# A change to a kernel

A Trainium2 kernel in raw Bass. Each change is traced through the code before it is run; then its result is given, and at the end why.

## The inputs

From the reference program:

~~~python
kernel_name = 'mk_vit_tower_d2_tok_img768_r4_b35e6d'
~~~

The reference program's inputs, by name, type and shape:

~~~text
x: float32 [16, 96, 96, 3]
L0_tok_W_proj: float32 [768, 192]
L0_tok_b_proj: float32 [192]
L0_tok_cls_token: float32 [1, 1, 192]
L0_tok_pos_embedding: float32 [37, 192]
L0_attn_ln1_g: float32 [192]
L0_attn_ln1_b: float32 [192]
L0_attn_Wq: float32 [192, 192]
L0_attn_bq: float32 [192]
L0_attn_Wk: float32 [192, 16]
L0_attn_bk: float32 [16]
L0_attn_Wv: float32 [192, 16]
L0_attn_bv: float32 [16]
L0_attn_ln2_g: float32 [192]
L0_attn_ln2_b: float32 [192]
L0_attn_Wg: float32 [192, 8]
L0_attn_bg: float32 [8]
L0_attn_W1: float32 [8, 192, 768]
L0_attn_b1: float32 [8, 768]
L0_attn_W2: float32 [8, 768, 192]
L0_attn_b2: float32 [8, 192]
L0_ffn_w1: float32 [192, 96]
L0_ffn_b1: float32 [96]
L0_ffn_w2: float32 [96, 8]
L0_ffn_b2: float32 [8]
L0_ffn_down_w: float32 [8, 192, 256]
L0_ffn_down_b: float32 [8, 256]
L0_ffn_up_w: float32 [8, 256, 192]
L0_ffn_gamma: float32 [192]
L0_ffn_beta: float32 [192]
L1_attn_w_qkv: float32 [192, 576]
L1_attn_w_proj: float32 [192, 192]
L1_attn_b_proj: float32 [192]
L1_attn_temperature: float32 [12, 1, 1]
L1_ffn_slots: float32 [64, 192]
L1_ffn_scale: float32 [64]
L1_ffn_fc1_weight: float32 [64, 192, 768]
L1_ffn_fc1_bias: float32 [64, 768]
L1_ffn_fc2_weight: float32 [64, 768, 192]
L1_ffn_fc2_bias: float32 [64, 192]
L1_ffn_norm_weight: float32 [192]
~~~

## The kernel

This version passes the check below. Parts that the changes do not touch are left out, as marked.

~~~python
from contextlib import ExitStack
import numpy as np
import concourse.bass as bass
from concourse import mybir
F32 = mybir.dt.float32
I32 = mybir.dt.int32
ALU = mybir.AluOpType
ACT = mybir.ActivationFunctionType
X = mybir.AxisListType.X
B, IMG, PATCH, CH = 16, 96, 16, 3
D = 192
KH = D // 2
S = (IMG // PATCH) ** 2 + 1
NTOK = B * S
IPT = 3
TR = IPT * S
TT = -(-B // IPT)
NPAD = TR * TT
LAST = NTOK - (TT - 1) * TR
NH = NTOK // 2
HEADS, HD = 12, 16
HH = HEADS // 2
HW = HH * S
NE = 8
FF = 768
FT = FF // 128
DZ = 256
ZT = DZ // 128
SLOTS = 64
# ... lines 30 to 36 left out
LN_EPS = 1e-5
RT = 128
NRT = (NTOK + NE * (RT - 1)) // RT
LEVELS = -(-NTOK // RT)
CONSTS = {}
# ... lines 42 to 49 left out
def constant_table():
    c = np.zeros((128, NCONST), np.float32)
    def put(name, a):
        lo, hi = CONSTS[name]
# ... lines 54 to 62 left out
    cos, sin = np.cos(ang), np.sin(ang)
# ... lines 64 to 78 left out
def bcast(ap, axis, n):
    ap = ap.unsqueeze(axis)
    shape = list(ap.shape)
    shape[axis] = n
    return ap.broadcast_to(shape)
def vit_tower(nc, w, consts, out):
    with ExitStack() as ctx:
        def sb(name, shape, dtype=F32):
            return ctx.enter_context(nc.sbuf_tensor(name, shape, dtype))
        sems = {}
        def sem(name):
            if name not in sems:
                sems[name] = ctx.enter_context(nc.semaphore(name))
            return sems[name]
        ps = ctx.enter_context(nc.psum_tensor("ps", [128, 8, 512], F32))
# ... lines 94 to 99 left out
        def carve(which, parts, n):
            lo = at[which]
            at[which] = lo + n
            assert at[which] <= QP * 3 * FF
            return (wa, wb)[which][0:parts, lo:lo + n]
# ... lines 105 to 107 left out
        downr = carve(0, KH, 2 * 2 * DZ).rearrange("p (u k f) -> p u k f", u=2, k=2)
        upr = carve(0, 128, 2 * ZT * D).rearrange("p (u j d) -> p u j d", u=2, j=ZT)
# ... lines 110 to 117 left out
        ob = carve(1, 128, 2 * D).rearrange("p (u d) -> p u d", u=2)
        at[1] = 0
        hT = carve(1, 128, (ZT + 1) * NPAD).rearrange("p (m n) -> p m n", m=ZT + 1)
        ohT = carve(1, 128, NPAD)
        xs = carve(1, RT, 2 * D).rearrange("p (u d) -> p u d", u=2)
        xk = carve(1, KH + 1, 2 * 2 * RT).rearrange("p (u k n) -> p u k n", u=2, k=2)
        hs = carve(1, RT, 2 * FF).rearrange("p (u f) -> p u f", u=2)
# ... lines 125 to 130 stand in the diff
        ntile = carve(1, TR, 3 * NE).rearrange("p (n e) -> p n e", n=3)
        below = carve(1, TR, NE * NE).rearrange("p (a b) -> p a b", a=NE)
        owner = carve(1, 1, NRT * NE).rearrange("p (t e) -> p t e", t=NRT)
# ... lines 134 to 140 stand in the diff
            lo, hi = CONSTS[name]
            return cst[0:parts, lo:hi]
        ident = const("ident")
        h = sb("h", [TR, TT, D])
# ... lines 145 to 151 stand in the diff
        nw = sb("nw", [TR, D])
        st = sb("st", [TR, TT, 6])
        mv = sb("mv", [TR, TT, 2])
        rs = sb("rs", [TR, 8])
        ve = sb("ve", [TR, 8])
        rs2 = sb("rs2", [TR, 8])
        rs3 = sb("rs3", [TR, 8])
        m6 = sb("m6", [TR, 4, TT])
        sst = sb("sst", [SLOTS, 12])
        place = sb("place", [TR, TT], I32)
        tile_expert = sb("tile_expert", [1, NRT], I32)
        xsorted = nc.dram_tensor("xsorted", (NRT * RT, D), F32).ap()
# ... lines 164 to 176 stand in the diff
                v = v.rearrange(f"p ({' '.join(names)}) -> p {' '.join(names)}", **dict(zip(names, dims)))
            return v
        posr = share(TR, D)
        addr = share(TR, D)
# ... lines 181 to 188 stand in the diff
        b2pad = share(128, D)
        w1s = share(KH, 2, KH)
# ... lines 191 to 193 left out
        downb = share(128, 2, ZT)
        gamma = share(TR, D)
        beta = share(TR, D)
        wqkv1 = share(KH, 2, 3 * D)
        wpr1 = share(KH, 2, D)
# ... lines 199 to 206 stand in the diff
        den = share(128, 2, HEADS)
        lg = share(TR, TT, NE)
# ... lines 209 to 212 left out
        used[0] = 0
# ... lines 214 to 217 left out
        hid = share(128, FF)
# ... lines 219 to 222 left out
        mxd = share(SLOTS, 2, B)
        mxc = share(TR, 2, TT)
        disp = cmT[0:SLOTS, :]
        def load(eng, dst, src, name):
            eng.dma_start(dst, src).then_inc(sem(name), 16)
# ... lines 228 to 238 left out
        N_TOK, N_ATT0, N_SMALL = 10, 6, 23
# ... lines 240 to 242 left out
        def w2_load(sp, u, e):
# ... lines 244 to 252 stand in the diff
        def fc2_load(sp, u, q, g):
            for s in (2 * q, 2 * q + 1):
                load(sp, fc2[:, u, s * FT * D:(s + 1) * FT * D], fc2d[g, s], f"ld_fc2_{u}_{q}")
# ... lines 256 to 275 left out
        def emb_out(m, n):
            return xT[:, m, 0:NTOK].rearrange("p (b s) -> p b s", s=S)[:, :, 1:S]\
# ... lines 278 to 280 left out
        def hid_out(k, par):
# ... lines 282 to 290 stand in the diff
        @block.sync
        def _(sp):
# ... lines 293 to 324 left out
            ):
                load(sp, dst, src, "ld_small")
# ... lines 327 to 330 left out
            for u in range(2):
# ... lines 332 to 338 stand in the diff
                fc1_load(sp, 0, q, 0)
# ... lines 340 to 363 left out
                load(sp, ysorted[(NRT - 2 + u) * RT:(NRT - 1 + u) * RT], ys[:, u], f"st_sorted_{u}")
# ... lines 365 to 372 stand in the diff
            replicate_v(sp)
            gather_heads(sp)
            for u in range(2):
                sp.wait_ge(sem(f"gather{u}"), 16 * PAIRS)
            for q in range(QP):
                fc2_load(sp, 1, q, 1)
            with sp.Fori(0, NG // 2 - 1) as g2:
# ... lines 380 to 391 left out
            rows = out.rearrange("b s d -> (b s) d")
# ... lines 393 to 405 left out
        def _(pe):
            idn = ident
            def mm(o, l, r, start=True, stop=True, **k):
                return pe.matmul(o, l, r, start=start, stop=stop, **k)
            def to_features(name, src):
                for j in range(TT // 2):
                    for i in range(2):
                        tt = 2 * j + i
                        pe.wait_ge(sem("rows"), TT * NORM[name] + tt + 1)
                        for c in range(2):
                            ins = pe.transpose(ps[0:KH, j, 256 * c + TR * i:256 * c + TR * i + TR],
                                               src[:, tt, KH * c:KH * c + KH], idn[0:TR, 0:TR])
                    ins.then_inc(sem("tp"), 1)
            def attention():
                def scores(j):
                    pe.wait_ge(sem("kblk"), j + 1)
                    if j >= 3:
                        pe.wait_ge(sem("s_read"), j - 2)
                    for c in range(2):
                        for i in range(2):
                            b = 2 * j + i
# ... lines 427 to 437 stand in the diff
                    for g in range(4):
# ... lines 439 to 444 stand in the diff
                        pe.wait_ge(sem("o_ready"), j - 1)
                    for g in range(4):
                        for i in range(2):
                            n = (64, S)[i]
                            ins = mm(ps[64 * i:64 * i + n, 5 + j % 2, 51 * g:51 * g + 51],
# ... lines 450 to 455 stand in the diff
                for v in range(2):
# ... lines 457 to 467 left out
                if k >= 1:
                    embed(pe, mm, k - 1)
            embed(pe, mm, KT - 1)
            pe.wait_ge(sem("emb_cols"), 4)
            for j in range(TT // 2):
                for i in range(2):
                    for c in range(2):
# ... lines 475 to 495 stand in the diff
                for k in range(2):
                    ins = mm(ps[0:TR, 6, NE * tt:NE * tt + NE], xT[:, k, TR * tt:TR * tt + TR], wg0[:, k, :],
# ... lines 498 to 501 left out
            mm(ps[0:TR, 5, 0:(TT + 1) * NE], before, oh[:].rearrange("p t e -> p (t e)"), True, False,
# ... lines 503 to 520 left out
            def tile_pair(p, last):
                for u in range(2):
# ... lines 523 to 525 left out
                    for n in range(2):
                        for k in range(2):
                            rows = KH + 1 - k
# ... lines 529 to 555 left out
            to_features("ffn", a)
            pe.wait_ge(sem("cols"), 3 * TURN["ffn"] + 3)
            for n in range(2):
                for k in range(2):
                    ins = mm(ps[0:KH, 6 + n, 0:NH], w1s[:, k, :], xT[:, k, NH * n:NH * n + NH], k == 0, k == 1)
            ins.then_inc(sem("router_mm"), 1)
            pe.wait_ge(sem("router_h"), 2)
# ... lines 563 to 580 stand in the diff
                        if tt >= 2:
                            pe.wait_ge(sem("ffn_y"), e * TT + tt)
# ... lines 583 to 591 stand in the diff
                for k in range(2):
                    ins = mm(ps[0:TR, 4 + tt // 2, D * (tt % 2):D * (tt % 2) + D], xT[:, k, TR * tt:TR * tt + TR],
# ... lines 594 to 608 left out
            for u in range(2):
                pe.wait_ge(sem(f"gather{u}"), 16 * PAIRS)
# ... lines 611 to 616 left out
            pe.wait_ge(sem("cols"), 3 * TURN["proj"] + 3)
            for tt in range(TT):
                for k in range(2):
                    ins = mm(ps[0:TR, 5 + tt // 2, D * (tt % 2):D * (tt % 2) + D], xT[:, k, TR * tt:TR * tt + TR],
# ... lines 621 to 623 left out
            to_features("tok", t)
            pe.wait_ge(sem("cols"), 3 * TURN["tok"] + 3)
# ... lines 626 to 637 stand in the diff
                ins = pe.transpose(ps[0:TR, 6, SLOTS * tt:SLOTS * tt + SLOTS], disp[:, TR * tt:TR * tt + TR],
                                   idn[0:SLOTS, 0:SLOTS])
# ... lines 640 to 655 left out
            with pe.Fori(0, NG // 2) as g2:
                for u in range(2):
# ... lines 658 to 662 left out
                    for q in range(QP):
                        pe.wait_ge(sem(f"ld_fc1_{u}_{q}"), g2 * 16 + 16)
# ... lines 665 to 676 left out
                    pe.wait_ge(sem("hid"), g * 2 + 2)
# ... lines 678 to 684 left out
                    for q in range(QP):
                        pe.wait_ge(sem(f"ld_fc2_{u}_{q}"), g2 * 32 + 32)
# ... lines 687 to 704 left out
                self.eng.wait_ge(self.sem, self.n)
# ... lines 706 to 720 stand in the diff
                                      ALU.subtract, ALU.mult).then_inc(sem("rows"), 1)
                dve.wait_ge(sem("rows"), TT * NORM[name] + TT)
            def attention():
                def before(j):
                    dve.wait_ge(sem("s_mm"), j + 1)
                    v = ps[:, j % 3, 0:HEADS * S].rearrange("p (h n) -> p h n", h=HEADS)
                    o = sc[:, j % 3, :].rearrange("p (h n) -> p h n", h=HEADS)
# ... lines 728 to 732 left out
                    dve.tensor_tensor(o, o, bcast(mx[:, j % 2, :], 2, S), ALU.subtract).then_inc(sem("s_sub"), 1)
                def after(j):
                    dve.wait_ge(sem("o_mm"), j + 1)
                    v = ps[0:101, 5 + j % 2, 0:204].rearrange("p (h d) -> p h d", h=HEADS)
                    step(dve.reciprocal(den[0:101, j % 2, :], v[:, :, HD:HD + 1].rearrange("p h o -> p (h o)")))
                    if j >= 2:
                        dve.wait_ge(sem(f"gather{j % 2}"), 32 * (j // 2))
                    dve.tensor_tensor(ob[0:101, j % 2, :].rearrange("p (h d) -> p h d", h=HEADS), v[:, :, 0:HD],
# ... lines 741 to 750 stand in the diff
            def first_max(src, mask):
                step(dve.tensor_reduce(m6[:, 0, :], src[:], X, ALU.max))
                step(dve.tensor_tensor(mask, src[:], bcast(m6[:, 0, :], 2, NE), ALU.is_equal))
                step(dve.tensor_tensor(key[:], mask, bcast(const("rev", TR), 1, TT), ALU.mult))
                step(dve.tensor_reduce(m6[:, 0, :], key[:], X, ALU.max))
                step(dve.tensor_tensor(mask, key[:], bcast(m6[:, 0, :], 2, NE), ALU.is_equal))
# ... lines 757 to 772 left out
            for j in range(TT // 2):
                dve.wait_ge(sem("emb_tp"), j + 1)
                ins = dve.tensor_tensor(h[:, 2 * j:2 * j + 2, :],
# ... lines 776 to 781 stand in the diff
            step(dve.tensor_tensor(sst[:, 8:9], sst[:, 6:7], sst[:, 6:7], ALU.mult))
# ... lines 783 to 799 stand in the diff
                    dve.wait_ge(sem("ld_att0"), 16 * N_ATT0)
                dve.tensor_tensor(qkv[:, 2 * j:2 * j + 2, :],
                                  ps[0:TR, 3 + j, 0:448].rearrange("p (i d) -> p i d", i=2),
                                  bcast(bqkv0[:], 1, 2), ALU.add).then_inc(sem("qkv0"), 1)
# ... lines 804 to 823 stand in the diff
            dve.wait_ge(sem("s0_exp"), 1)
            step(dve.tensor_scalar(s0[:, 1], s0[:, 0], float(HEADS), None, ALU.mult))
            step(dve.reciprocal(s0[:, 1], s0[:, 1]))
            step(dve.scalar_tensor_tensor(out=s0[:, 0], in0=s0[:, 0], scalar=float(HEADS), in1=s0[:, 1],
                                          op0=ALU.mult, op1=ALU.mult))
# ... lines 829 to 834 stand in the diff
            first_max(lg, oh1)
            dve.tensor_scalar(oh[:, TT - 1, :], oh[:, TT - 1, :], const("valid", TR), None, ALU.mult)\
# ... lines 837 to 839 left out
            step(dve.tensor_tensor(count, bcast(total, 2, LEVELS), bcast(const("level", TR), 1, NE), ALU.is_gt))
            step(dve.tensor_reduce(ntile[:, 0, :], count, X, ALU.add))
# ... lines 842 to 858 left out
            dve.tensor_copy(ohT[0:NE, 4 * TR:NPAD], ps[0:NE, 3, 0:2 * TR]).then_inc(sem("ohT"), 1)
# ... lines 860 to 873 left out
            def experts(name, gates):
                with dve.Fori(0, NE // 2) as e2:
                    for u in range(2):
# ... lines 877 to 881 left out
                        for tt in range(TT):
                            dve.wait_ge(sem(f"{name}_y_mm"), e * TT + (tt + 1))
                            dve.scalar_tensor_tensor(out=a[:, tt, :], in0=ps[0:TR, 4 + tt % 2, 0:D],
                                                     scalar=gcol[:, u, tt:tt + 1], in1=a[:, tt, :],
# ... lines 886 to 894 stand in the diff
            step(dve.tensor_reduce(m6[:, 0, :], lg[:], X, ALU.max))
            dve.tensor_tensor(lg[:], lg[:], bcast(m6[:, 0, :], 2, NE), ALU.subtract).then_inc(sem("router_sub"), 1)
            dve.wait_ge(sem("router_exp"), 1)
            step(dve.tensor_reduce(m6[:, 0, :], lg[:], X, ALU.add))
            step(dve.reciprocal(m6[:, 1, :], m6[:, 0, :]))
            step(dve.tensor_tensor(lg[:], lg[:], bcast(m6[:, 1, :], 2, NE), ALU.mult))
# ... lines 901 to 912 left out
            dve.tensor_tensor(gate[:], oh1, bcast(m6[:, 1, :], 2, NE), ALU.mult).then_inc(sem("ffn_y"), 1)
            step(dve.tensor_tensor(h[:], h[:], bcast(beta[:], 1, TT), ALU.add))
            experts("ffn", gate)
            stats(a).then_inc(sem("var"), 1)
            dve.wait_ge(sem("var"), VARIANCE["u"] + 1)
# ... lines 918 to 921 left out
            dve.wait_ge(sem("rstd"), ROOT["u"] + 1)
# ... lines 923 to 933 left out
            for j in range(TT // 2):
                dve.wait_ge(sem("proj_mm"), j + 1)
                ins = dve.tensor_tensor(h[:, 2 * j:2 * j + 2, :], h[:, 2 * j:2 * j + 2, :],
                                        ps[0:TR, 5 + j, 0:2 * D].rearrange("p (i d) -> p i d", i=2), ALU.add)
            step(ins)
            stats(h).then_inc(sem("var"), 1)
            dve.wait_ge(sem("var"), VARIANCE["tok0"] + 1)
            for tt in range(TT):
                dve.scalar_tensor_tensor(out=a[:, tt, :], in0=h[:, tt, :], scalar=mv[:, tt, 0:1], in1=nw[:],
# ... lines 943 to 948 stand in the diff
            dve.wait_ge(sem("rows"), TT * NORM["tok"] + TT)
            dve.wait_ge(sem("squares"), TT)
# ... lines 951 to 961 stand in the diff
                ins = dve.tensor_tensor(by_image(disp[:, NH * n:NH * n + NH]), by_image(ps[0:SLOTS, 4 + n, 0:NH]),
                                        bcast(mxd[:, 0, 8 * n:8 * n + 8], 2, S), ALU.subtract)
            ins.then_inc(sem("disp_sub"), 1)
            dve.wait_ge(sem("comb_mm"), 1)
            cps = ps[0:TR, 3, 0:TT * SLOTS].rearrange("p (t s) -> p t s", t=TT)
            step(dve.tensor_reduce(mxc[:, 0, :], cps, X, ALU.max))
            dve.tensor_tensor(comb[:], cps, bcast(mxc[:, 0, :], 2, SLOTS), ALU.subtract).then_inc(sem("comb_sub"), 1)
            dve.wait_ge(sem("disp_exp"), 1)
            dd = by_image(disp[:, 0:NTOK])
            step(dve.tensor_reduce(mxd[:, 0, :], dd, X, ALU.add))
            step(dve.reciprocal(mxd[:, 1, :], mxd[:, 0, :]))
            dve.tensor_tensor(dd, dd, bcast(mxd[:, 1, :], 2, S), ALU.mult).then_inc(sem("disp"), 1)
# ... lines 974 to 976 left out
            dve.tensor_tensor(comb[:], comb[:], bcast(mxc[:, 1, :], 2, SLOTS), ALU.mult).then_inc(sem("comb"), 1)
            dve.wait_ge(sem("disp_tp"), 1)
            dve.tensor_tensor(dmt[:], bcast(ps[0:TR, 6, 0:TT * SLOTS].rearrange("p (t s) -> p t s", t=TT), 2, IPT),
                              bcast(bcast(const("vmask", TR), 1, TT), 3, SLOTS), ALU.mult).then_inc(sem("dm"), 1)
# ... lines 981 to 998 left out
        def _(act):
            def columns(name, affine=None):
                for j in range(TT // 2):
                    act.wait_ge(sem("tp"), 3 * TURN[name] + j + 1)
                    lo, hi = 2 * TR * j, 2 * TR * j + 2 * TR
                    if affine is None:
                        act.activation(xT[:, :, lo:hi], ps[0:KH, j, :].rearrange("p (c n) -> p c n", c=2)[:, :, 0:2 * TR],
                                       ACT.Copy).then_inc(sem("cols"), 1)
# ... lines 1007 to 1010 left out
                    ins.then_inc(sem("cols"), 1)
            def attention():
                def values(j):
                    if j >= 2:
                        act.wait_ge(sem("o_mm"), j - 1)
                    for x in range(IPT):
                        ins = act.activation(
                            vblk[:, j % 2, :, 17 * x:17 * x + HD],
                            vrep[:, 2 * j:2 * j + 2, :].rearrange("p i (g n) -> p (i g) n", g=4)[:, :, HD * x:HD * x + HD],
                            ACT.Identity, scale=const("vmask", TR)[:, x:x + 1])
                    ins.then_inc(sem("vblk"), 1)
                def exps(j):
                    act.wait_ge(sem("s_sub"), j + 1)
                    act.activation(sc[:, j % 3, :], sc[:, j % 3, :], ACT.Exp, scale=HD ** -0.5).then_inc(sem("exp"), 1)
                act.wait_ge(sem("v_ones"), 1)
                act.wait_ge(sem("vrep"), 16 * 9)
                values(0)
# ... lines 1028 to 1041 stand in the diff
                    act.wait_ge(sem("patches_tp"), 2 * (k - 4) + 2)
                act.activation(rows_of(k), xin[:, 2 * k:2 * k + 2].rearrange("p r v c -> p v r c"), ACT.Copy)\
                    .then_inc(sem("patches_rows1"), 1)
                for kk in (k - 1, k):
                    act.wait_ge(sem("patches_tp"), 2 * kk + 2)
                    act.activation(patT[:, kk, 288:576], ps[0:KH, (2 * kk + 1) % 4, 0:288], ACT.Copy)\
# ... lines 1048 to 1050 left out
            for n in range(2):
                act.activation(emb_out(1, n), emb_in(1, n), ACT.Copy).then_inc(sem("emb_cols"), 1)
# ... lines 1053 to 1055 left out
            act.activation(s0[:, 0], s0[:, 0], ACT.Exp, scale=HD ** -0.5).then_inc(sem("s0_exp"), 1)
# ... lines 1057 to 1084 left out
            for n in range(2):
                act.activation(rT[:, NH * n:NH * n + NH], ps[0:KH, 6 + n, 0:NH], ACT.Gelu, bias=b1s[:, 0:1])\
# ... lines 1087 to 1089 left out
            with act.Fori(0, NE // 2) as e2:
                for u in range(2):
                    e = e2 * 2 + u
# ... lines 1093 to 1099 stand in the diff
                act.wait_ge(sem("qk1_mm"), q + 1)
                dst = (qT, kT)[q // 4]
                act.activation(dst[:, q // 2 % 2, NH * (q % 2):NH * (q % 2) + NH], ps[0:KH, q % 4, 0:NH], ACT.Copy)\
# ... lines 1103 to 1105 left out
            for tt in range(TT):
                act.wait_ge(sem("centred"), tt + 1)
# ... lines 1108 to 1113 stand in the diff
            act.activation(comb[:], comb[:], ACT.Exp).then_inc(sem("comb_exp"), 1)
            for c in range(3):
                act.wait_ge(sem("y_mm"), c + 1)
                act.activation(ycmp[64:128, c], ps[64:128, c, :].rearrange("p (b j) -> p j b", b=B), ACT.Copy)\
                    .then_inc(sem("y_copied"), 1)
            with act.Fori(0, NG) as g:
                act.wait_ge(sem("fc1_used"), g + 2)
                for n in range(2):
                    act.activation(hid[:, 384 * n:384 * n + 384], ps[:, n, 0:384], ACT.Gelu).then_inc(sem("hid"), 1)
                act.wait_ge(sem("cm_tp"), g + 2)
                act.activation(cmT[:, 3 * TR:NPAD], ps[:, 4, 0:3 * TR], ACT.Copy).then_inc(sem("cmT"), 1)
                act.wait_ge(sem("hidT_tp"), g * 2 + 2)
                for par in range(2):
                    act.activation(hid_out(1, par), hid_in(1, par), ACT.Copy).then_inc(sem("hidT"), 1)
        @block.gpsimd
        def _(pool):
# ... lines 1130 to 1135 stand in the diff
                if floor:
                    step(ins)
                    ins = pool.tensor_scalar(out_, out_, 1e5, None, ALU.min)
                ins.then_inc(sem("rstd"), 1)
            def keys():
                for j in range(B // 2):
                    if j >= 2:
                        pool.wait_ge(sem("s_mm"), j - 1)
                    for i in range(2):
                        b = 2 * j + i
                        for c in range(2):
                            ins = pool.tensor_tensor(kblk[:, j % 2, c, i, :].rearrange("p (x n) -> p x n", x=HH),
                                                     bcast(kT[:, c, S * b:S * b + S], 1, HH),
                                                     bcast(const("kmask", KH), 2, S), ALU.mult)
                    ins.then_inc(sem("kblk"), 1)
            plus = (LN_EPS, None, ALU.add)
            pool.memset(xT[:], 0.0)
            pool.memset(b2pad[:], 0.0)
            pool.memset(oh[:, TT, :], 0.0)
# ... lines 1155 to 1175 stand in the diff
            pool.wait_ge(sem("place"), 1)
            for tt in range(TT):
# ... lines 1178 to 1182 left out
            for tt in range(TT):
# ... lines 1184 to 1190 stand in the diff
            pool.tensor_copy(vblk[:].rearrange("p u n (x c) -> p (u n) x c", x=IPT)[:, :, :, HD],
# ... lines 1192 to 1206 stand in the diff
            pool.wait_ge(sem("y_copied"), 6)
            with pool.Fori(0, NG // 2) as g2:
# ... lines 1209 to 1230 left out
def kernel(**inputs):
# ... lines 1232 to 1239 left out
    table = constant_table()
# ... lines 1241 to 1246 left out
~~~

## The check

Each version is built for the chip and then run in the instruction-level simulator with its race detector on. The run must end, and the outputs must be finite and agree with the reference within bounds. A version can fail by a data race, a semaphore race, a deadlock, NaN or inf, wrong values, a read of memory that it has not written, or a refusal by the build. The simulator fills memory that was never written with NaN and refuses most reads of bytes that still belong to an earlier tile. The race detector takes semaphore waits and drains, with what follows from them, as order. Queue order serves between TensorE's matmuls and transposes, except in the row-tile case below; on another engine it does not order a compute instruction's write after an earlier compute instruction's read, whatever the distance. It also counts as data races, when nothing orders them, two engines on one PSUM bank and 32-partition quadrant, reads included; two matmuls from different row tiles of one tiling mode into one bank and quadrant; and two Pool instructions in which different Q7 cores both read or both write the same 16 partitions, the cores being counted from each operand's start partition. A wait on an engine's compute instruction covers its earlier compute instructions. Most reads of SBUF or PSUM bytes last written under another tensor's name are refused, padding included.

## Change 1, to the kernel above

~~~diff
--- before.py
+++ after.py
@@ -125,6 +125,7 @@
         hk = carve(1, 128, 2 * FT * RT).rearrange("p (u m n) -> p u m n", u=2, m=FT)
         ys = carve(1, RT, 2 * D).rearrange("p (u d) -> p u d", u=2)
         zeros = carve(1, RT, NRT // 2 * D)
+        krot, ktmp, kq = (carve(1, TR, TT * HD).rearrange("p (t d) -> p t d", t=TT) for _ in range(3))
         order = carve(1, TR, 2 * TR)
         before, ones = order[:, 0:TR], order[:, TR:2 * TR]
         count = carve(1, TR, NE * LEVELS).rearrange("p (e l) -> p e l", e=NE)
@@ -134,7 +135,7 @@
         owned = carve(1, 1, NRT)
         prow = carve(1, TR, TT * NE).rearrange("p (t e) -> p t e", t=TT)
         psum_row = carve(1, TR, TT)
-        zT = hT[:, 0:ZT, :]
+        zT = (hT[:, 0:ZT, :], hs.rearrange("p u f -> p (u f)")[:, 0:ZT * NPAD].rearrange("p (m n) -> p m n", m=ZT))
         rT = hT[0:KH, ZT, :]
         cst = sb("cst", [128, NKEEP])
         def const(name, parts=128):
@@ -145,7 +146,7 @@
         a = sb("a", [TR, TT, D])
         t = sb("t", [TR, TT, D])
         xT = sb("xT", [KH, 2, NPAD])
-        slT = sb("slT", [KH, 2, SLOTS])
+        slT = sb("slT", [KH, 2, 2 * SLOTS])
         slots = sb("slots", [SLOTS, D])
         slsc = sb("slsc", [SLOTS, 1])
         lnv = sb("lnv", [KH, 4, 2])
@@ -164,13 +165,13 @@
         ysorted = nc.dram_tensor("ysorted", (NRT * RT, D), F32).ap()
         fb1 = sb("fb1", [128, 2, FF])
         fb2 = sb("fb2", [128, 2, D])
-        shared = sb("shared", [128, 8416])
+        shared = sb("shared", [128, 8288])
         used = [0]
         def share(parts, *dims):
             n = int(np.prod(dims))
             lo = used[0]
             used[0] += n
-            assert used[0] <= 8416, used[0]
+            assert used[0] <= 8288, used[0]
             v = shared[0:parts, lo:lo + n]
             names = "abcd"[:len(dims)]
             if len(dims) > 1:
@@ -181,8 +182,6 @@
         wqkv0 = share(KH, 2, D + 2 * HD)
         bqkv0 = share(TR, D + 2 * HD)
         qkv = share(TR, TT, D + 2 * HD)
-        krot = share(TR, TT, HD)
-        ktmp = share(TR, TT, HD)
         s0 = share(TR, 2, TT, HEADS)
         wg0 = share(KH, 2, NE)
         bg0 = share(TR, NE)
@@ -199,8 +198,6 @@
         bpr1 = share(TR, D)
         temp = share(128, HEADS)
         dmask = share(128, HEADS, S)
-        rtmp = share(TR, TT, D)
-        used[0] -= TT * D
         sc = share(128, 3, HEADS * S)
         pT = share(TR, 2, 512)
         mx = share(128, 2, HEADS)
@@ -244,9 +241,10 @@
             load(sp, w2r[:, u], w2d[bass.ds(e, 1)].rearrange("o p m d -> p (o m) d"), f"ld_w2_{u}")
         def expert_of(sp, tile):
             return sp.value_load(tile_expert[0:1, bass.ds(tile, 1)], min_val=0, max_val=NE - 1)
-        def ffn_load(sp, u, e):
+        def down_load(sp, u, e):
             load(sp, downr[:, u], downd[e], f"ld_down_{u}")
             load(sp, downb[:, u], downbd[e], f"ld_down_{u}")
+        def up_load(sp, u, e):
             load(sp, upr[:, u], upd[e], f"ld_up_{u}")
         def fc1_load(sp, u, q, g):
             load(sp, fc1[:, u, q * 3 * FF:(q + 1) * 3 * FF], fc1d[g, q], f"ld_fc1_{u}_{q}")
@@ -282,9 +280,10 @@
             return hidT[:, 3 * k:3 * k + 3, par, :].rearrange("p m (q two b) -> p m q two b", q=QP, two=2)[:, :, :, par, :]
         def hid_in(k, par):
             return ps[:, 3 + k, 0:384].rearrange("p (m q two b) -> p m q two b", m=3, q=QP, two=2)[:, :, :, par, :]
-        NORM = {n: i for i, n in enumerate(("in0", "ln1", "ln2", "ffn", "ln3", "tok"))}
-        ROOT = {n: i for i, n in enumerate(("slots", "in0", "ln1", "ln2", "ffn", "u", "ln3", "tok0", "tok"))}
-        VARIANCE = {n: i for i, n in enumerate(("slots", "in0", "ln2", "ffn", "u", "ln3", "tok0"))}
+        NORM = {n: i for i, n in enumerate(("ln1", "ln2", "ffn", "ln3", "tok"))}
+        ROOT = {n: i for i, n in enumerate(("ln1", "in0", "slots", "ln2", "ffn", "u", "ln3", "tok0", "tok"))}
+        VARIANCE = {n: i for i, n in enumerate(("in0", "slots", "ln2", "ffn", "u", "ln3", "tok0"))}
+        VARIANCE["ln1"] = VARIANCE["in0"]
         TURN = {n: i for i, n in enumerate(("ln1", "ln2", "ffn", "ln3", "proj", "tok"))}
         PAIRS = B // 2
         block = ctx.enter_context(nc.Block())
@@ -332,7 +331,8 @@
                 load(sp, xsorted[u * NRT // 2 * RT:(u + 1) * NRT // 2 * RT].rearrange("(k p) d -> p k d", p=RT),
                      zeros.rearrange("p (k d) -> p k d", d=D), f"st_sorted_{u}")
             for u in range(2):
-                ffn_load(sp, u, u)
+                down_load(sp, u, u)
+                up_load(sp, u, u)
             for u in range(2):
                 bias_load(sp, u, u)
             for q in range(QP):
@@ -365,8 +365,10 @@
             with sp.Fori(0, NE // 2 - 1) as e2:
                 for u in range(2):
                     e = e2 * 2 + u
-                    sp.wait_ge(sem("ffn_y_mm"), TT * e + TT)
-                    ffn_load(sp, u, e + 2)
+                    sp.wait_ge(sem("ffn_z"), e * 4 + 4)
+                    down_load(sp, u, e + 2)
+                    sp.wait_ge(sem("ffn_y_mm"), e * TT + TT)
+                    up_load(sp, u, e + 2)
             sp.wait_ge(sem("ffn_y_mm"), TT * NE)
             for q in range(QP):
                 fc1_load(sp, 1, q, 1)
@@ -427,11 +429,7 @@
                             ins = mm(ps[64 * i:64 * i + 64, j % 3, HW * c:HW * c + HW],
                                      qT[:, c, S * b:S * b + 64], kblk[:, j % 2, c, i, :])
                     ins.then_inc(sem("s_mm"), 1)
-                scores(0)
-                scores(1)
-                for j in range(PAIRS):
-                    if j + 2 < PAIRS:
-                        scores(j + 2)
+                def transposes(j):
                     pe.wait_ge(sem("exp"), j + 1)
                     if j >= 2:
                         pe.wait_ge(sem("pT"), j - 1)
@@ -439,6 +437,7 @@
                         ins = pe.transpose(ps[0:TR, 3 + j % 2, 128 * g:128 * g + 128],
                                            sc[:, j % 3, TR * g:TR * g + TR], idn)
                     ins.then_inc(sem("pT_mm"), 1)
+                def outputs(j):
                     pe.wait_ge(sem("pT"), j + 1)
                     pe.wait_ge(sem("vblk"), j + 1)
                     if j >= 2:
@@ -450,6 +449,15 @@
                                      pT[:, j % 2, 128 * g + 64 * i:128 * g + 64 * i + n],
                                      vblk[:, j % 2, 4 * i + g, :])
                     ins.then_inc(sem("o_mm"), 1)
+                scores(0)
+                scores(1)
+                for j in range(PAIRS + 1):
+                    if j + 2 < PAIRS:
+                        scores(j + 2)
+                    if j < PAIRS:
+                        transposes(j)
+                    if j >= 1:
+                        outputs(j - 1)
             pe.wait_ge(sem("ld_cst"), 16)
             pe.wait_ge(sem("ld_wproj"), 16)
             for k in range(KT):
@@ -475,21 +483,21 @@
                         ins = pe.transpose(ps[0:TR, j, D * i + KH * c:D * i + KH * c + KH],
                                            xT[:, c, TR * (2 * j + i):TR * (2 * j + i) + TR], idn[0:KH, 0:KH])
                 ins.then_inc(sem("emb_tp"), 1)
+            to_features("ln1", t)
+            pe.wait_ge(sem("cols"), 3 * TURN["ln1"] + 3)
+            pe.wait_ge(sem("ld_att0"), 16 * N_ATT0)
+            W3 = D + 2 * HD
+            for tt in range(TT):
+                for k in range(2):
+                    ins = mm(ps[0:TR, 3 + tt // 2, W3 * (tt % 2):W3 * (tt % 2) + W3],
+                             xT[:, k, TR * tt:TR * tt + TR], wqkv0[:, k, :], k == 0, k == 1)
+                if tt % 2:
+                    ins.then_inc(sem("qkv0_mm"), 1)
             pe.wait_ge(sem("slots_rows"), 1)
             for c in range(2):
                 ins = pe.transpose(ps[0:KH, 7, SLOTS * c:SLOTS * c + SLOTS], slots[:, KH * c:KH * c + KH],
                                    idn[0:SLOTS, 0:SLOTS])
             ins.then_inc(sem("slots_tp"), 1)
-            to_features("ln1", t)
-            pe.wait_ge(sem("cols"), 3 * TURN["ln1"] + 3)
-            pe.wait_ge(sem("ld_att0"), 16 * N_ATT0)
-            W3 = D + 2 * HD
-            for tt in range(TT):
-                for k in range(2):
-                    ins = mm(ps[0:TR, 3 + tt // 2, W3 * (tt % 2):W3 * (tt % 2) + W3],
-                             xT[:, k, TR * tt:TR * tt + TR], wqkv0[:, k, :], k == 0, k == 1)
-                if tt % 2:
-                    ins.then_inc(sem("qkv0_mm"), 1)
             to_features("ln2", t)
             pe.wait_ge(sem("cols"), 3 * TURN["ln2"] + 3)
             for tt in range(TT):
@@ -563,18 +571,21 @@
             for tt in range(TT):
                 ins = mm(ps[0:TR, 6, NE * tt:NE * tt + NE], rT[:, TR * tt:TR * tt + TR], w2s[:])
             ins.then_inc(sem("logits_mm"), 1)
-            pe.wait_ge(sem("ffn_y"), 1)
-            with pe.Fori(0, NE // 2) as e2:
+            def hidden(u, e2, after):
+                pe.wait_ge(sem(f"ld_down_{u}"), e2 * 32 + 32)
+                if after is not None:
+                    pe.wait_ge(sem("ffn_z"), after)
+                for j in range(ZT):
+                    for n in range(2):
+                        for k in range(2):
+                            ins = mm(ps[:, 2 * j + n, 0:NH], downr[:, u, k, j:DZ:ZT], xT[:, k, NH * n:NH * n + NH],
+                                     k == 0, k == 1)
+                        ins.then_inc(sem("ffn_z_mm"), 1)
+            def expert_pair(e2, last):
                 for u in range(2):
                     e = e2 * 2 + u
-                    pe.wait_ge(sem(f"ld_down_{u}"), e2 * 32 + 32)
-                    for j in range(ZT):
-                        for n in range(2):
-                            q = 2 * j + n
-                            for k in range(2):
-                                ins = mm(ps[:, q, 0:NH], downr[:, u, k, j:DZ:ZT], xT[:, k, NH * n:NH * n + NH],
-                                         k == 0, k == 1)
-                            ins.then_inc(sem("ffn_z_mm"), 1)
+                    if not (last and u):
+                        hidden(1 - u, e2 + u, e * 4 + 4)
                     pe.wait_ge(sem("ffn_z"), e * 4 + 4)
                     pe.wait_ge(sem(f"ld_up_{u}"), e2 * 16 + 16)
                     for tt in range(TT):
@@ -583,9 +594,13 @@
                         else:
                             pe.wait_ge(sem("ffn_y"), e * TT + 1)
                         for j in range(ZT):
-                            ins = mm(ps[0:TR, 4 + tt % 2, 0:D], zT[:, j, TR * tt:TR * tt + TR], upr[:, u, j, :],
+                            ins = mm(ps[0:TR, 4 + tt % 2, 0:D], zT[u][:, j, TR * tt:TR * tt + TR], upr[:, u, j, :],
                                      j == 0, j == ZT - 1)
                         ins.then_inc(sem("ffn_y_mm"), 1)
+            hidden(0, 0, None)
+            with pe.Fori(0, NE // 2 - 1) as e2:
+                expert_pair(e2, False)
+            expert_pair(NE // 2 - 1, True)
             to_features("ln3", t)
             pe.wait_ge(sem("cols"), 3 * TURN["ln3"] + 3)
             for tt in range(TT):
@@ -626,12 +641,12 @@
             pe.wait_ge(sem("slT"), 1)
             for n in range(2):
                 for k in range(2):
-                    ins = mm(ps[0:SLOTS, 4 + n, 0:NH], slT[:, k, :], xT[:, k, NH * n:NH * n + NH], k == 0, k == 1)
-            ins.then_inc(sem("disp_mm"), 1)
-            for tt in range(TT):
-                for k in range(2):
-                    ins = mm(ps[0:TR, 3, SLOTS * tt:SLOTS * tt + SLOTS], xT[:, k, TR * tt:TR * tt + TR],
-                             slT[:, k, :], k == 0, k == 1)
+                    ins = mm(ps[:, 4 + n, 0:NH], slT[:, k, :], xT[:, k, NH * n:NH * n + NH], k == 0, k == 1)
+                ins.then_inc(sem("disp_mm"), 1)
+            pe.wait_ge(sem("logits"), 2)
+            for tt in range(TT):
+                ins = pe.transpose(ps[0:TR, 3, SLOTS * tt:SLOTS * tt + SLOTS], hid[0:SLOTS, TR * tt:TR * tt + TR],
+                                   idn[0:SLOTS, 0:SLOTS])
             ins.then_inc(sem("comb_mm"), 1)
             pe.wait_ge(sem("disp"), 1)
             for tt in range(TT):
@@ -706,15 +721,16 @@
         @block.vector
         def _(dve):
             step = Steps(dve, "dve_step")
-            def stats(src):
-                for tt in range(TT):
-                    ins = dve.bn_stats(st[:, tt, :], src[:, tt, :])
-                step(ins)
+            def stats(src, done=False):
+                if not done:
+                    for tt in range(TT):
+                        ins = dve.bn_stats(st[:, tt, :], src[:, tt, :])
+                    step(ins)
                 for tt in range(TT):
                     ins = dve.bn_aggr(mv[:, tt, :], st[:, tt, :])
                 return ins
-            def normalise(name, src, dst):
-                stats(src).then_inc(sem("var"), 1)
+            def normalise(name, src, dst, done=False):
+                stats(src, done).then_inc(sem("var"), 1)
                 dve.wait_ge(sem("rstd"), ROOT[name] + 1)
                 for tt in range(TT):
                     dve.tensor_scalar(dst[:, tt, :], src[:, tt, :], mv[:, tt, 0:1], rs[:, tt:tt + 1],
@@ -741,10 +757,11 @@
                                       bcast(den[0:101, j % 2, :], 2, HD), ALU.mult).then_inc(sem("o_ready"), 1)
                 before(0)
                 before(1)
-                for j in range(PAIRS):
+                for j in range(PAIRS + 1):
                     if j + 2 < PAIRS:
                         before(j + 2)
-                    after(j)
+                    if j >= 1:
+                        after(j - 1)
                 for u in range(2):
                     dve.wait_ge(sem(f"gather{u}"), 16 * PAIRS)
             oh1 = oh[:, 0:TT, :]
@@ -776,6 +793,16 @@
                                         ps[0:TR, j, 0:2 * D].rearrange("p (i d) -> p i d", i=2),
                                         bcast(posr[:], 1, 2), ALU.add)
             step(ins)
+            stats(h).then_inc(sem("var"), 1)
+            dve.wait_ge(sem("var"), VARIANCE["in0"] + 1)
+            dve.wait_ge(sem("rstd"), ROOT["ln1"] + 1)
+            for tt in range(TT):
+                dve.tensor_scalar(t[:, tt, :], h[:, tt, :], mv[:, tt, 0:1], rs2[:, tt:tt + 1],
+                                  ALU.subtract, ALU.mult).then_inc(sem("rows"), 1)
+            dve.wait_ge(sem("rstd"), ROOT["in0"] + 1)
+            for tt in range(TT):
+                dve.tensor_scalar(a[:, tt, :], h[:, tt, :], mv[:, tt, 0:1], rs[:, tt:tt + 1],
+                                  ALU.subtract, ALU.mult)
             dve.wait_ge(sem("ld_small"), 16 * N_SMALL)
             step(dve.bn_stats(sst[:, 0:6], slots[:]))
             step(dve.bn_aggr(sst[:, 6:8], sst[:, 0:6]))
@@ -783,17 +810,6 @@
             dve.tensor_tensor(sst[:, 9:10], sst[:, 8:9], sst[:, 7:8], ALU.add).then_inc(sem("var"), 1)
             step(dve.tensor_tensor(dmask[:], bcast(const("eye"), 1, HEADS), bcast(temp[:], 2, S), ALU.mult))
             step(dve.tensor_scalar(dmask[:], dmask[:], -1.0, 1.0, ALU.mult, ALU.add))
-            dve.wait_ge(sem("rstd"), ROOT["slots"] + 1)
-            dve.tensor_scalar(slots[:], slots[:], sst[:, 10:11], slsc[:, 0:1], ALU.mult, ALU.mult)\
-                .then_inc(sem("slots_rows"), 1)
-            dve.wait_ge(sem("slots_tp"), 1)
-            dve.tensor_copy(slT[:], ps[0:KH, 7, 0:2 * SLOTS].rearrange("p (c n) -> p c n", c=2))\
-                .then_inc(sem("slT"), 1)
-            normalise("in0", h, a)
-            dve.wait_ge(sem("rstd"), ROOT["ln1"] + 1)
-            for tt in range(TT):
-                dve.tensor_scalar(t[:, tt, :], h[:, tt, :], mv[:, tt, 0:1], rs2[:, tt:tt + 1],
-                                  ALU.subtract, ALU.mult).then_inc(sem("rows"), 1)
             for j in range(TT // 2):
                 dve.wait_ge(sem("qkv0_mm"), j + 1)
                 if j == 0:
@@ -804,20 +820,20 @@
             dve.wait_ge(sem("qkv0"), TT // 2)
             def heads(ap, n):
                 return ap.rearrange("p t (h e) -> p t h e", h=n)
-            def rope(src, dst, tmp, n):
-                def table(name, lo, hi):
-                    return bcast(bcast(const(name, TR)[:, lo:hi], 1, n), 1, TT)
-                half = HD // 2
-                dve.tensor_tensor(heads(dst, n), heads(src, n), table("cos", 0, HD), ALU.mult)
-                dve.tensor_tensor(heads(tmp, n)[:, :, :, 0:half], heads(src, n)[:, :, :, half:HD],
-                                  table("sin", 0, half), ALU.mult)
-                step(dve.tensor_tensor(heads(tmp, n)[:, :, :, half:HD], heads(src, n)[:, :, :, 0:half],
-                                       table("sin", half, HD), ALU.mult))
-                return dve.tensor_tensor(dst, dst, tmp, ALU.add)
-            step(rope(qkv[:, :, 0:D], t[:], rtmp, HEADS))
-            step(rope(qkv[:, :, D:D + HD], krot[:], ktmp[:], 1))
+            half = HD // 2
+            def table(name, lo, hi):
+                return bcast(const(name, TR)[:, lo:hi], 1, TT)
+            k0 = qkv[:, :, D:D + HD]
+            dve.tensor_tensor(krot, k0, table("cos", 0, HD), ALU.mult)
+            dve.tensor_tensor(ktmp[:, :, 0:half], k0[:, :, half:HD], table("sin", 0, half), ALU.mult)
+            step(dve.tensor_tensor(ktmp[:, :, half:HD], k0[:, :, 0:half], table("sin", half, HD), ALU.mult))
+            step(dve.tensor_tensor(krot, krot, ktmp, ALU.add))
+            dve.tensor_tensor(kq, krot, table("cos", 0, HD), ALU.mult)
+            step(dve.tensor_tensor(ktmp, krot, table("sin", 0, HD), ALU.mult))
+            dve.tensor_tensor(kq[:, :, 0:half], kq[:, :, 0:half], ktmp[:, :, half:HD], ALU.add)
+            step(dve.tensor_tensor(kq[:, :, half:HD], kq[:, :, half:HD], ktmp[:, :, 0:half], ALU.add))
             q4 = heads(t[:], HEADS)
-            step(dve.tensor_tensor(q4, q4, bcast(krot[:], 2, HEADS), ALU.mult))
+            step(dve.tensor_tensor(q4, heads(qkv[:, :, 0:D], HEADS), bcast(kq, 2, HEADS), ALU.mult))
             step(dve.tensor_reduce(s0[:, 0], q4, X, ALU.add))
             step(dve.tensor_tensor(s0[:, 1], s0[:, 0], s0[:, 0], ALU.max))
             dve.tensor_tensor(s0[:, 0], s0[:, 0], s0[:, 1], ALU.subtract).then_inc(sem("s0_sub"), 1)
@@ -829,6 +845,14 @@
             step(dve.tensor_tensor(q4, bcast(s0[:, 0], 3, HD), bcast(qkv[:, :, D + HD:D + 2 * HD], 2, HEADS), ALU.mult))
             step(dve.tensor_tensor(a[:], a[:], t[:], ALU.add))
             normalise("ln2", a, t)
+            dve.wait_ge(sem("rstd"), ROOT["slots"] + 1)
+            dve.tensor_scalar(slots[:], slots[:], sst[:, 10:11], slsc[:, 0:1], ALU.mult, ALU.mult)\
+                .then_inc(sem("slots_rows"), 1)
+            dve.wait_ge(sem("slots_tp"), 1)
+            for i in range(2):
+                ins = dve.tensor_copy(slT[:, :, SLOTS * i:SLOTS * i + SLOTS],
+                                      ps[0:KH, 7, 0:2 * SLOTS].rearrange("p (c n) -> p c n", c=2))
+            ins.then_inc(sem("slT"), 1)
             dve.wait_ge(sem("gate_mm"), 1)
             step(dve.tensor_tensor(lg[:], ps[0:TR, 6, 0:TT * NE].rearrange("p (t e) -> p t e", t=TT),
                                    bcast(bg0[:], 1, TT), ALU.add))
@@ -886,9 +910,15 @@
                                                      op0=ALU.mult, op1=ALU.add).then_inc(sem(f"{name}_y"), 1)
                 dve.wait_ge(sem(f"{name}_y"), NE * TT + 1)
             step(dve.tensor_tensor(h[:], h[:], a[:], ALU.add))
-            dve.wait_ge(sem("gathered"), 16 * TT)
-            step(dve.tensor_tensor(h[:], h[:], t[:], ALU.add))
-            normalise("ffn", h, a)
+            for tt in range(TT):
+                dve.wait_ge(sem(f"gathered{tt}"), 16)
+                dve.tensor_tensor(h[:, tt, :], h[:, tt, :], t[:, tt, :], ALU.add).then_inc(sem("gather_sum"), 1)
+                if tt:
+                    dve.wait_ge(sem("gather_sum"), tt)
+                    dve.bn_stats(st[:, tt - 1, :], h[:, tt - 1, :])
+            dve.wait_ge(sem("gather_sum"), TT)
+            step(dve.bn_stats(st[:, TT - 1, :], h[:, TT - 1, :]))
+            normalise("ffn", h, a, True)
             dve.wait_ge(sem("logits_mm"), 1)
             step(dve.tensor_tensor(lg[:], ps[0:TR, 6, 0:TT * NE].rearrange("p (t e) -> p t e", t=TT),
                                    bcast(b2s[:], 1, TT), ALU.add))
@@ -943,6 +973,8 @@
                                          op0=ALU.subtract, op1=ALU.mult).then_inc(sem("centred"), 1)
             dve.wait_ge(sem("centred"), TT)
             dve.wait_ge(sem("rstd"), ROOT["tok"] + 1)
+            step(dve.scalar_tensor_tensor(out=rs3[:, 0:TT], in0=rs2[:, 0:TT], scalar=1e5, in1=m6[:, 3, :],
+                                          op0=ALU.mult, op1=ALU.min))
             for tt in range(TT):
                 dve.tensor_scalar(t[:, tt, :], a[:, tt, :], rs3[:, tt:tt + 1], None, ALU.mult)\
                     .then_inc(sem("rows"), 1)
@@ -951,11 +983,11 @@
             for tt in range(TT):
                 ins = dve.tensor_scalar(a[:, tt, :], a[:, tt, :], rs2[:, tt:tt + 1], None, ALU.mult)
             step(ins)
-            dve.wait_ge(sem("disp_mm"), 1)
             dve.wait_ge(sem("soft_zero"), 1)
             def by_image(ap):
                 return ap.rearrange("p (b s) -> p b s", s=S)
             for n in range(2):
+                dve.wait_ge(sem("disp_mm"), n + 1)
                 ins = dve.tensor_reduce(mxd[:, 0, 8 * n:8 * n + 8], by_image(ps[0:SLOTS, 4 + n, 0:NH]), X, ALU.max)
             step(ins)
             for n in range(2):
@@ -1028,14 +1060,14 @@
                 exps(0)
                 exps(1)
                 for j in range(PAIRS):
-                    if j + 1 < PAIRS:
-                        values(j + 1)
                     if j + 2 < PAIRS:
                         exps(j + 2)
                     act.wait_ge(sem("pT_mm"), j + 1)
                     if j >= 2:
                         act.wait_ge(sem("o_mm"), j - 1)
                     act.activation(pT[:, j % 2, :], ps[0:TR, 3 + j % 2, :], ACT.Copy).then_inc(sem("pT"), 1)
+                    if j + 1 < PAIRS:
+                        values(j + 1)
             for k in range(1, KT, 2):
                 act.wait_ge(sem(f"ld_x{k // 2}"), 16)
                 if k >= 4:
@@ -1093,7 +1125,7 @@
                     act.wait_ge(sem(f"ld_down_{u}"), e2 * 32 + 32)
                     for q in range(2 * ZT):
                         act.wait_ge(sem("ffn_z_mm"), e * 4 + (q + 1))
-                        act.activation(zT[:, q // 2, NH * (q % 2):NH * (q % 2) + NH], ps[:, q, 0:NH], ACT.Gelu,
+                        act.activation(zT[u][:, q // 2, NH * (q % 2):NH * (q % 2) + NH], ps[:, q, 0:NH], ACT.Gelu,
                                        bias=downb[:, u, q // 2:q // 2 + 1]).then_inc(sem("ffn_z"), 1)
             columns("ln3")
             for q in range(8):
@@ -1108,6 +1140,11 @@
                 act.activation(t[:, tt, :], a[:, tt, :], ACT.Square, accum_out=m6[:, 2, tt:tt + 1])\
                     .then_inc(sem("squares"), 1)
             columns("tok")
+            act.wait_ge(sem("soft_zero"), 1)
+            for n in range(2):
+                act.wait_ge(sem("disp_mm"), n + 1)
+                act.activation(hid[0:SLOTS, NH * n:NH * n + NH], ps[0:SLOTS, 4 + n, 0:NH], ACT.Copy)\
+                    .then_inc(sem("logits"), 1)
             act.wait_ge(sem("disp_sub"), 1)
             act.activation(disp[:, 0:NTOK], disp[:, 0:NTOK], ACT.Exp).then_inc(sem("disp_exp"), 1)
             act.wait_ge(sem("comb_sub"), 1)
@@ -1130,6 +1167,8 @@
             step = Steps(pool, "pool_step")
             def root(out_, in_, eps, name, rows=TR, n=TT, floor=False):
                 pool.wait_ge(sem("var"), VARIANCE[name] + 1)
+                if ROOT[name]:
+                    pool.wait_ge(sem("rstd"), ROOT[name])
                 half = const("mhalf", rows)[:, 0:n]
                 step(pool.tensor_scalar(ve[0:rows, 0:n], in_, *eps))
                 ins = pool.tensor_tensor(out_, ve[0:rows, 0:n], half, ALU.pow)
@@ -1155,21 +1194,15 @@
             pool.memset(fb1[:], 0.0)
             pool.memset(fb2[:], 0.0).then_inc(sem("pads_zero"), 1)
             pool.wait_ge(sem("ld_cst"), 16)
-            root(sst[:, 10:11], sst[:, 9:10], (float(D), None, ALU.mult), "slots", SLOTS, 1, True)
+            twice = (1.0 + LN_EPS, LN_EPS * LN_EPS, ALU.mult, ALU.add)
+            root(rs2[:, 0:TT], mv[:, :, 1], twice, "ln1")
             root(rs[:, 0:TT], mv[:, :, 1], plus, "in0")
-            def second_root(name):
-                step(pool.tensor_tensor(ve[:, 0:TT], rs[:, 0:TT], rs[:, 0:TT], ALU.mult))
-                step(pool.tensor_tensor(ve[:, 0:TT], ve[:, 0:TT], mv[:, :, 1], ALU.mult))
-                step(pool.tensor_scalar(ve[:, 0:TT], ve[:, 0:TT], *plus))
-                step(pool.tensor_tensor(ve[:, 0:TT], ve[:, 0:TT], const("mhalf", TR)[:, 0:TT], ALU.pow))
-                return pool.tensor_tensor(rs2[:, 0:TT], rs[:, 0:TT], ve[:, 0:TT], ALU.mult)
-            pool.wait_ge(sem("rstd"), ROOT["in0"] + 1)
-            second_root("ln1").then_inc(sem("rstd"), 1)
             pool.wait_ge(sem("emb_cols"), 4)
             pool.memset(zeros, 0.0).then_inc(sem("zeros"), 1)
             pool.memset(xk[:], 1.0).then_inc(sem("xk_ones"), 1)
             pool.memset(ohT[:], 0.0)
             pool.memset(hT[:, :, NTOK:NPAD], 0.0).then_inc(sem("h_pads"), 1)
+            root(sst[:, 10:11], sst[:, 9:10], (float(D), None, ALU.mult), "slots", SLOTS, 1, True)
             root(rs[:, 0:TT], mv[:, :, 1], plus, "ln2")
             for u in range(2):
                 pool.wait_ge(sem(f"st_sorted_{u}"), 16)
@@ -1184,7 +1217,7 @@
                 n = TR if tt < TT - 1 else LAST
                 pool.indirect_dma_start(t[0:n, tt, :], None, ysorted,
                                         bass.IndirectOffsetOnAxis(ap=place[0:n, tt:tt + 1], axis=0))\
-                    .then_inc(sem("gathered"), 16)
+                    .then_inc(sem(f"gathered{tt}"), 16)
             for name in ("ffn", "u", "ln3"):
                 root(rs[:, 0:TT], mv[:, :, 1], plus, name)
             pool.memset(qT[:, :, NTOK:NPAD], 0.0).then_inc(sem("q_pads"), 1)
@@ -1192,15 +1225,11 @@
                              bcast(const("vmask", TR), 1, 16)).then_inc(sem("v_ones"), 1)
             pool.wait_ge(sem("qk1"), 8)
             keys()
-            root(rs[:, 0:TT], mv[:, :, 1], plus, "tok0")
-            pool.wait_ge(sem("rstd"), ROOT["tok0"] + 1)
-            step(second_root("tok0"))
+            root(rs2[:, 0:TT], mv[:, :, 1], twice, "tok0")
             pool.wait_ge(sem("squares"), TT)
-            step(pool.tensor_tensor(ve[:, 0:TT], rs2[:, 0:TT], rs2[:, 0:TT], ALU.mult))
-            step(pool.tensor_tensor(ve[:, 0:TT], ve[:, 0:TT], m6[:, 2, :], ALU.mult))
-            step(pool.tensor_tensor(ve[:, 0:TT], ve[:, 0:TT], const("mhalf", TR)[:, 0:TT], ALU.pow))
-            step(pool.tensor_scalar(ve[:, 0:TT], ve[:, 0:TT], 1e5, None, ALU.min))
-            pool.tensor_tensor(rs3[:, 0:TT], rs2[:, 0:TT], ve[:, 0:TT], ALU.mult).then_inc(sem("rstd"), 1)
+            pool.tensor_tensor(m6[:, 3, :], m6[:, 2, :], const("mhalf", TR)[:, 0:TT], ALU.pow)\
+                .then_inc(sem("rstd"), 1)
+            pool.memset(hid[0:SLOTS, NTOK:NPAD], 0.0)
             pool.memset(cmT[:], 0.0)
             pool.memset(hidT[:], 0.0).then_inc(sem("soft_zero"), 1)
             pool.wait_ge(sem("comb"), 1)
~~~

### Trace

**Step 1. The diff in order.**
- Carves: `krot, ktmp, kq` go into `wb`; `zT` becomes a pair, `hT[:, 0:ZT]` and a flat view of `hs`; `slT` doubles to 128 columns per half.
- `shared` shrinks to 8288; `krot`, `ktmp` and `rtmp` leave it.
- `ffn_load` is split into `down_load` and `up_load`, paced by `ffn_z` and `ffn_y_mm`.
- `NORM`, `ROOT` and `VARIANCE` are renumbered; "ln1" shares the variance of "in0".
- TensorE: attention is skewed by one pair; the slots transpose moves after the qkv0 matmuls; the FFN becomes `hidden`/`expert_pair`; dispatch logits cover 128 partitions of banks 4 and 5; comb logits come from transposes of `hid` into bank 3.
- VectorE: `stats(done)`, skewed attention, ln1/in0 by hand, factored rope, later slots, `gathered{tt}`, `rs3`, per-half `disp_mm`.
- ScalarE: `values` moves later, `zT[u]`, and new copies of banks 4 and 5 into `hid`.
- Pool: chained roots, `twice`, a power into `m6[:, 3]`, and a memset of the `hid` pad.

**Step 2. Space.** TR=111, TT=6, NPAD=666, NRT=12, LEVELS=5. The carve ends run hT 1998, ohT 2664, xs 3048, xk 3560, hs 5096, hk 6632, ys 7016, zeros 8168, k buffers 8456, order 8678, count 8718, ntile 8742, below 8806, owner 8902, owned 8914, prow 8962, psum_row 8968. `hid_in` splits 128 into QP·2·16, so QP=4 and the limit is 9216. It fits. The view of `hs` needs 2·666=1332 of its 1536 columns. The `shared` sum cannot be formed, as some shares are left out.

**Step 3. Can the k buffers hit live embedding data in `wb`?** Their first write follows `dve.wait_ge(sem("qkv0_mm"), j + 1)`. Those matmuls come after every embedding matmul in TensorE's order, and matmuls complete in program order. This holds off the older readers.

**Step 4. Roots.** With `twice`, v(1+ε)+ε² raised to −1/2 equals rs·(v·rs²+ε)^−1/2, the old product. `ROOT` order is ln1 0, in0 1, slots 2, ln2 3. Pool issues them in that order, and each waits for `rstd` to reach `ROOT[name]`, so `ve` is not reused early. `var` runs in0 1, slots 2, ln2 3, matching DVE's order. For tok, min(1e5·rs2, ss^−1/2) equals rs2·min((rs2²·ss)^−1/2, 1e5). Values agree.

**Step 5. Rope.** The score is the sum of rot(q)·rot(k). Moving the rotation to k gives kq = cos·krot plus the half-swapped sin·krot. The code computes `ktmp = krot*sin` over 16 columns, then adds `ktmp[half:]` to the low half and `ktmp[:half]` to the high half, which is the transpose. Each dependent pair has a `step` between.

**Step 6. Attention skew: deadlock or lost ordering?**
- j=0: TensorE runs scores(2), transposes(0).
- j=1: scores(3), transposes(1), outputs(0) on pT≥1 and vblk≥1. ScalarE supplies vblk 1 from `values(0)` before its loop.
- j=4: outputs(3) needs pT≥4, vblk≥4 and o_ready≥2. ScalarE produced `values(3)` in iteration 2 after o_mm≥2, and VectorE ran after(1) in iteration 2.
- j=8: only outputs(7) and after(7) run.

before(j+2) overwrites sc of pair j−1. Its s_mm≥j+3 follows transposes(j−1) in TensorE order. pT(j) waits o_mm≥j−1, and bank 5+j%2 waits for `o_ready`. No cycle appears.

**Step 7. FFN pipeline.** `hidden(0, 0, None)` writes banks 0-3. Then e=0 calls `hidden(1, 0, 4)`: ld_down_1≥32 and ffn_z≥4, so ScalarE has read all four banks. e=1 calls `hidden(0, 1, 8)` with ld_down_0≥64, which is expert 2. At e=5, `hidden(0, 3, 24)` is expert 6; the last pair runs `hidden(1, 3, 28)` and then stops. The removed ffn_y≥1 wait survives as `ffn_y >= e*TT+1` before the first up matmul. `down_load` for e+2 follows ffn_z≥4e+4, when both `downr` and `downb` have been read.

**Step 8. Does zT[u] get overwritten while read?** ScalarE writes for e+2 only after its ffn_z_mm, and TensorE issues that matmul after the up matmuls of e. Columns 592 to 665 of the `hs` copy hold older expert data rather than zeros. They feed only rows 37 to 110 of tile 5, which are padding; `disp` takes only NTOK columns. The writers of `hs` are left out, so its full coverage cannot be traced from the printed lines.

**Step 9. Gather.** Each `gathered{tt}` rises by exactly 16 and is waited at 16. `bn_stats` of tile tt−1 follows gather_sum≥tt. `normalise(..., True)` then skips the duplicate. This closes.

**Step 10. Comb transposes and `hid`.** Pool clears columns 592 to 665 before the `soft_zero` increment. ScalarE fills 0 to 591 as two 296-column halves, and TensorE waits logits≥2. ScalarE waited for `soft_zero`, so the pad is ordered too. Bank 3 gets 6·64=384 columns and fits.

**Step 11. Who reads banks 4 and 5 after `disp_mm`?** TensorE increments once per n. VectorE does:
`dve.wait_ge(sem("disp_mm"), n + 1)`, then `dve.tensor_reduce(mxd..., by_image(ps[0:SLOTS, 4 + n, 0:NH]), ...)`.
ScalarE does:
`act.wait_ge(sem("disp_mm"), n + 1)`, then `act.activation(hid[0:SLOTS, ...], ps[0:SLOTS, 4 + n, 0:NH], ACT.Copy)`.
For n=0 both are released at disp_mm=1, on bank 4, partitions 0-63, quadrants 0 and 1. For n=1 the same happens on bank 5.

**Step 12. Is there an edge between the two?** Both engines waited on `soft_zero`, which is Pool's. VectorE waits for nothing from ScalarE before the reduce: `squares` precedes the copies. Its subtract reads the same banks before `comb_mm` is waited. ScalarE waits on `disp_sub` only after both copies. So reduce and copy, and also subtract and copy, are unordered in both directions. The Trainium skill's PSUM page says a ScalarE read with a VectorE read in one bank and quadrant raises PSUM_COLLISION and mostly returns wrong data. `slT` is doubled, so the same logits also stand on partitions 64-127, in other quadrants, yet ScalarE's copy names partitions 0-63.

**Step 13. Weighing.** The collision lies wholly in printed lines and needs no unlucky schedule for a detector that works from waits. The arithmetic, the FFN double buffer and the attention skew close on what is printed. The unseen coverage of `hs` and the `shared` total are weaker doubts. The forecast is a data race: ScalarE's `hid` copy against VectorE's `mxd` reduce on PSUM bank 4, then bank 5.

Verdict before the run: it fails with a data race (chance of passing: 4 in 100).

### Result

The version failed with a data race.

~~~text
PsumBankConflict: PSUM bank conflict (core 0): Activation READ(ps) and the earlier DVE READ(ps) both use PSUM bank 4, partitions 0-31, and nothing orders them: the earlier instruction is DVE instruction #363 and engine Activation is only synchronized with DVE instructions through #356.
Prior Instruction I-2274 : DVE TensorReduce wait:S[disp_mm]>=1 out=[dt.float32@shared_set+7770:[[8288, 64], [1, 8]]] in=[dt.float32@ps_set+2048:[[4096, 64], [37, 8], [1, 37]]] op=AluOpType.max axis=AxisListType.X 
Current Instruction I-2626 : ACT Activation wait:S[disp_mm]>=1 out=[dt.float32@shared_set+3840:[[8288, 64], [1, 296]]] in=[dt.float32@ps_set+2048:[[4096, 64], [1, 296]], 0, 1, 0] func=ActivationFunctionType.Copy  update:S[logits]++1
~~~

## Trying a fix

Steps 11 and 12 found it. The message's ACT Activation (I-2626) and DVE TensorReduce (I-2274) both start at disp_mm 1 and read PSUM bank 4, partitions 0-31. The repair must part their quadrants; the doubled `slT` already puts the same logits on partitions 64-127.

~~~diff
--- before.py
+++ after.py
@@ -1144,5 +1144,5 @@
             for n in range(2):
                 act.wait_ge(sem("disp_mm"), n + 1)
-                act.activation(hid[0:SLOTS, NH * n:NH * n + NH], ps[0:SLOTS, 4 + n, 0:NH], ACT.Copy)\
+                act.activation(hid[0:SLOTS, NH * n:NH * n + NH], ps[SLOTS:2 * SLOTS, 4 + n, 0:NH], ACT.Copy)\
                     .then_inc(sem("logits"), 1)
             act.wait_ge(sem("disp_sub"), 1)
~~~

ScalarE now reads quadrants 2 and 3 of banks 4 and 5, while VectorE's reduce and subtract stay in quadrants 0 and 1, so no bank and quadrant is shared. The values are equal, and no space or count changes. The new risk is a source starting at partition 64 with its destination at 0. A later fault hidden by the first is also possible, though the transposes already wait for `logits`. A pass is likely. Chance of passing: 85 in 100.

The patched version passed the check.

The pass confirms that ScalarE may copy partitions 64-127 of banks 4 and 5 into partitions 0-63 of `hid` while VectorE reads partitions 0-63; the patched version was not run on a chip. The patch cures the fault: the readers use different quadrants. It adds no wait and gives up no part of the change. The try's "must part their quadrants" is too strict: having VectorE wait for the copies would also order the two readers, though they would then no longer overlap.

## Why change 1 failed

The rule is the message's, and the Trainium skill's PSUM page has it too: two engines on one bank and 32-partition quadrant collide, reads against reads included, unless something orders them. A semaphore that releases both readers is no order between them. Before change 1 the comb logits came from matmuls into bank 3, so ScalarE did not read these dispatch logits in banks 4 and 5. That page measured the error and mostly wrong data for this engine pair when the accesses overlap, so the results on a chip could be wrong too (this kernel was not run on one).

The trace in hindsight. Steps 11 and 12 decided it, by quoting both reads released at disp_mm 1 and showing that no edge joins them. Step 12 also pointed to the second copy of the logits on partitions 64-127, which the patch uses. Step 2's carve ends recount to 8968 against 9216, with QP=4 inferred from a view whose last size is not printed. Step 8 left the writers of `hs` open, and step 2 the `shared` sum. The patched version keeps both layouts and passes: its build settles the `shared` sum, which the printed assert checks, and its run settles the `hs` point for the simulator only. The subtract against copy race of step 12, and the bank 5 pair, are not named by the message; in the patched version both pairs are in different quadrants.

To carry over. When a change adds a second engine's access to a PSUM bank, a read included, look for a wait or a chain of waits that orders the two engines, as well as for the waits from the matmul to each, or for different banks or quadrants. A shared producer semaphore alone does not order the engines that it releases.
